# Adaptive layer norm transformer layer with causal attention and routed experts

A Trainium2 kernel in raw Bass, and a series of changes to it. Each change is traced through the code, then its result is given.

The kernel runs one program per engine, each looping over the 8 batch items, and orders the programs only by counting semaphores. For every item it normalises and modulates the tokens, splits queries and keys into bf16 parts that SP stacks by DMA, and runs causal attention in 12 steps of 8 exponential units. It then adds the gated projection, normalises again, routes each token to two experts, and sums 12 feed-forward units into `norm`. The PSUM buffers `st` and `s1` are used in pairs, while `pv` and `misc` are single banks handed between the tensor, scalar and vector engines by counts such as `raw_ready`, `misc_full` and `o_ready`. Setup values such as `guard` lie in the buffer `probs`, which attention later overwrites.

## The inputs

The reference program's inputs, by name, type and shape:

~~~text
L0_attn_x: float32 [8, 1024, 256]
L0_attn_w_qkv: float32 [256, 768]
L0_attn_w_o: float32 [256, 256]
L0_ffn_w12: float32 [8, 512, 256]
L0_ffn_w3: float32 [8, 256, 256]
L0_ffn_shared_w1: float32 [1024, 256]
L0_ffn_shared_w2: float32 [1024, 256]
L0_ffn_shared_w3: float32 [256, 1024]
L0_ffn_router_w: float32 [8, 256]
L0_ffn_expert_bias: float32 [8]
L0_c: float32 [8, 256]
L0_wmod: float32 [256, 1536]
~~~

## The kernel

This version passes the check below.

~~~python
from contextlib import ExitStack
import concourse.bass as bass
from concourse import mybir
ALU = mybir.AluOpType
ACT = mybir.ActivationFunctionType
AX = mybir.AxisListType
F32 = mybir.dt.float32
BF16 = mybir.dt.bfloat16
P = 128
B, T, D = 8, 1024, 256
NH, HD = 16, 16
NT, NF = T // P, D // P
GH = 4
NG = NH // GH
VW = HD + 1
NE, RH, SH = 8, 256, 1024
NU = SH // RH + NE
NS = SH // RH
EPS = 1e-5
SCALE = 1.0 / 16.0
NEG = -1e30
Q_PART = (0, 0, 1, 0, 1, 2)
K_PART = (0, 1, 0, 2, 1, 0)
KS = HD * len(Q_PART)
SHIFT = 2
CHUNKS = []
for q0, nq, order in ((0, 512, (0, 1, 3, 2)), (512, 256, (0, 1, 2, 3, 4, 5)), (768, 256, (0, 1, 2, 3, 4, 5, 6, 7))):
    at, pieces = 0, []
    for kt in order:
        first = max(0, kt * P - q0)
        pieces.append((kt, first, nq - first, at))
        at += nq - first
    CHUNKS.append((q0, nq, pieces, at))
PTW = max(c[3] for c in CHUNKS)
NC = len(CHUNKS)
STEPS = NG * NC
UNITS = 2 * GH
DIAG = (((0, 512, 3), (896, 512, 1)), ((1024, 256, 2),), ((1536, 256, 2),))
MAXCH = [(qt, 0, (qt + 1) * P, True, qt) for qt in range(4)]
for qt in range(4, NT):
    MAXCH += [(qt, 0, 512, False, NT + qt - 4), (qt, 512, (qt + 1) * P - 512, True, qt)]
NM = len(MAXCH)
S1_UNITS = 20
ST_LN1, ST_QK, ST_V, ST_ATT = 0, NF, NF + NG, NF + NG + 2
ST_OT = ST_ATT + STEPS * UNITS
ST_OP = ST_OT + NF
ST_LN2 = ST_OP + 2
ST_FFN = ST_LN2 + NF
ST_USES = ST_FFN + NU * 4
S1_FFN = NG * GH * NM
S1_USES = S1_FFN + NU * NT
MISC = ["max0", "out0", "max1", "out1", "out2", "out3", "max2", "out4", "out5", "out6", "max3",
        "out7", "out8", "out9", "out10", "out11", "router"]
MISC_AT = {name: i for i, name in enumerate(MISC)}
MISC_USES = len(MISC)
MASKS = sum(len(d) for d in DIAG) * GH * NG
DVE_STEPS = 56
POOL_SET = 8 + NE
DVE_SETUP = 8
def adaln_layer(nc, x, w_qk, w_v, w_o, ffn_w, router_w, bias, c_t, w_mod, out):
    assert ST_USES % 2 == 0 and S1_USES % 2 == 0 and STEPS % 2 == 0
    gates_dram = nc.dram_tensor("gates", [B, 2 * D], F32).ap()
    x_v = x.rearrange("b (t p) d -> b p t d", p=P)
    out_v = out.rearrange("b (t p) d -> b p t d", p=P)
    with ExitStack() as ctx:
        def sb(name, shape, dt):
            return ctx.enter_context(nc.sbuf_tensor(name, shape, dt))
        def psum(name, shape, dt):
            return ctx.enter_context(nc.psum_tensor(name, shape, dt))
        def sem(name):
            return ctx.enter_context(nc.semaphore(name))
        probs = sb("probs", [P, 2, GH * PTW], F32)
        q_stack = sb("q_stack", [P, NG, GH, T], BF16)
        k_stack = sb("k_stack", [P, NG, GH, T], BF16)
        x_sb = sb("x_sb", [P, NT, D], F32)
        norm = sb("norm", [P, NT, D], F32)
        feat = sb("feat", [P, NF, T], F32)
        v_sb = sb("v_sb", [P, NT, NH * VW + 16], F32)
        o_tok = sb("o_tok", [P, NT, D], F32)
        small = sb("small", [P, 1024], F32)
        wqk_sb = sb("wqk_sb", [P, NG, NF, P], F32)
        wv_sb = sb("wv_sb", [P, NF, D], F32)
        wo_sb = sb("wo_sb", [P, NF, D], F32)
        rw_sb = sb("rw_sb", [P, NF, NE], F32)
        ffn_sb = sb("ffn_sb", [P, 2, NF * 2 * RH + 2 * D], F32)
        gates = sb("gates_sb", [P, 2, D], F32)
        mask = sb("mask", [P, 512], BF16)
        junk = sb("junk", [P, 2, 512], BF16)
        ident = sb("ident", [P, P], F32)
        ident_b = sb("ident_b", [P, P], BF16)
        max_part = sb("max_part", [P, GH, NT + 4], F32)
        max_bf = sb("max_bf", [P, NT, SHIFT, GH], BF16)
        l_inv = sb("l_inv", [P, 4 * GH], F32)
        stats = sb("stats", [P, NT, 6], F32)
        mean_var = sb("mean_var", [P, NT, 2], F32)
        rstd = sb("rstd", [P, 3, NT], F32)
        mod_t = sb("mod_t", [P, B, 8], F32)
        mod_col = sb("mod_col", [P, 8], F32)
        bias_sb = sb("bias_sb", [P, NE], F32)
        desc = sb("desc", [P, NE], F32)
        score = sb("score", [P, NT, NE], F32)
        choice = sb("choice", [P, NT, NE], F32)
        hot = sb("hot", [P, 2, NT, NE], F32)
        peak = sb("peak", [P, NT], F32)
        gate = sb("gate", [P, NU, NT], F32)
        eps = sb("eps", [P, 1], F32)
        flat = probs[:, :, :].rearrange("p a n -> p (a n)")
        wmod_sb = flat[:, 0:NF * 6 * D].rearrange("p (f n) -> p f n", f=NF)
        mod_sb = flat[0:B, 4096:4096 + 6 * D]
        guard = flat[0:B, 6144:6144 + 4 * D].rearrange("p (a m n) -> p a m n", a=2, m=2)
        ct_sb = flat[:, 8192:8192 + NF * B]
        silu_c = flat[:, 8448:8448 + NF * B].rearrange("p (f b) -> p f b", f=NF)
        parts = [probs[:, 0, g * 1536:(g + 1) * 1536].bitcast(BF16).rearrange("p (a n) -> p a n", a=3) for g in range(NG)]
        rest = [probs[:, 1, g * T:(g + 1) * T] for g in range(NG)]
        o_raw = small[:, 0:512]
        shift_rows = small[0:SHIFT * GH, 512:1024].bitcast(BF16)
        silu_h = small[:, :].rearrange("p (a n) -> p a n", a=2)
        hidden = o_tok[:, :, :].rearrange("p t d -> p (t d)").rearrange("p (s h n) -> p s h n", s=2, h=2)
        w_up = [ffn_sb[:, s, 0:NF * 2 * RH].rearrange("p (f n) -> p f n", f=NF) for s in range(2)]
        w_down = [ffn_sb[:, s, NF * 2 * RH:].rearrange("p (h n) -> p h n", h=2) for s in range(2)]
        st = [psum(f"st{i}", [P, 1024], F32) for i in range(2)]
        s1 = [psum(f"s1_{i}", [P, 512], F32) for i in range(2)]
        pv = psum("pv", [P, 512], F32)
        misc = psum("misc", [P, 512], F32)
        misc_b = misc[:, :].bitcast(BF16)
        weights_in = sem("weights_in")
        pool_set = sem("pool_set")
        x_in, gates_in, out_done, gates_stored = sem("x_in"), sem("gates_in"), sem("out_done"), sem("gates_stored")
        ffn_in = [sem(f"ffn_in{s}") for s in range(2)]
        stacked = [sem(f"stacked{g}") for g in range(NG)]
        shift_in = sem("shift_in")
        st_full, s1_full, pv_full, misc_full = sem("st_full"), sem("s1_full"), sem("pv_full"), sem("misc_full")
        s1_free, scaled = sem("s1_free"), sem("scaled")
        dve_step, waits_apart = sem("dve_step"), sem("waits_apart")
        var_ready, std_ready, norm_ready = sem("var_ready"), sem("std_ready"), sem("norm_ready")
        feat_ready, mod_ready = sem("feat_ready"), sem("mod_ready")
        part0_ready, rest_ready, part1_ready, part2_ready = sem("part0"), sem("rest"), sem("part1"), sem("part2")
        v_ready, max_ready, rows_ready = sem("v_ready"), sem("max_ready"), sem("rows_ready")
        exp_done, masked = sem("exp_done"), sem("masked")
        raw_ready, o_ready, x2_ready = sem("raw_ready"), sem("o_ready"), sem("x2_ready")
        score_ready, gate_ready, sum_zero = sem("score_ready"), sem("gate_ready"), sem("sum_zero")
        silu_ready, hidden_ready, out_ready = sem("silu"), sem("hidden_ready"), sem("out_ready")
        c_ready, guard_ready = sem("c_ready"), sem("guard_ready")
        block = ctx.enter_context(nc.Block())
        def apart(engine):
            engine.sem_inc(waits_apart, 1)
        def s1_quota(u):
            return min(GH * NM, GH * NM * u // S1_UNITS)
        @block.sync
        def _(sp):
            loads = ((ct_sb, c_t), (wmod_sb, w_mod), (wqk_sb[:, :, :, :], w_qk), (wv_sb[:, :, :], w_v),
                     (wo_sb[:, :, :], w_o), (rw_sb[:, :, :], router_w), (bias_sb[:, :], bias))
            for dst, src in loads:
                sp.dma_start(dst, src).then_inc(weights_in, 16)
            sp.wait_ge(guard_ready, 1)
            sp.dma_start(gates_dram, guard[:, 0, :, :]).then_inc(gates_stored, 16)
            sp.wait_ge(gates_stored, 16)
            with sp.Fori(0, B) as b:
                sp.wait_ge(out_ready, b)
                sp.dma_start(x_sb[:, :, :], x_v[bass.ds(b, 1)].rearrange("o p t d -> (o p) t d")).then_inc(x_in, 16)
                sp.dma_start(gates[:, :, :].rearrange("p m n -> p (m n)"),
                             gates_dram[bass.ds(b, 1), :].to_broadcast([P, 2 * D])).then_inc(gates_in, 16)
                for g in range(NG):
                    sp.wait_ge(part2_ready, b * NG + g + 1)
                    for i in range(len(Q_PART)):
                        rows = slice(HD * i, HD * i + HD)
                        sp.dma_start(q_stack[rows, g, :, :], parts[g][0:64, Q_PART[i], :]).then_inc(stacked[g], 16)
                        sp.dma_start(k_stack[rows, g, :, :], parts[g][64:128, K_PART[i], :]).then_inc(stacked[g], 16)
                for g in range(NG):
                    sp.wait_ge(rows_ready, b * NG + g + 1)
                    sp.dma_start(q_stack[KS:KS + SHIFT, g, :, :], shift_rows).then_inc(shift_in, 16)
                for s in range(2):
                    sp.dma_start(ffn_sb[:, s, :], ffn_w[s]).then_inc(ffn_in[s], 16)
                with sp.Fori(1, NU // 2) as up:
                    for s in range(2):
                        sp.wait_ge(s1_free, b * S1_USES + up * (2 * NT) + (4 + S1_FFN + (s - 1) * NT))
                        sp.dma_start(ffn_sb[:, s, :], ffn_w[bass.ds(up * 2 + s, 1)].rearrange("o p n -> (o p) n")).then_inc(ffn_in[s], 16)
                sp.wait_ge(out_ready, b + 1)
                sp.dma_start(out_v[bass.ds(b, 1)].rearrange("o p t d -> (o p) t d"), norm[:, :, :]).then_inc(out_done, 16)
            sp.wait_ge(out_done, 16 * B)
        @block.gpsimd
        def _(pool):
            gp = nc.gpsimd
            gp.memset(ident[:, :], 0.0).then_inc(pool_set, 1)
            gp.memset(mask[:, :], 0.0).then_inc(pool_set, 1)
            gp.memset(v_sb[:, :, :], 1.0).then_inc(pool_set, 1)
            gp.memset(gate[:, :, :], 1.0).then_inc(pool_set, 1)
            gp.memset(eps[:, :], EPS).then_inc(pool_set, 1)
            for e in range(NE):
                gp.memset(desc[:, e:e + 1], float(NE - e)).then_inc(pool_set, 1)
            pool.wait_ge(pool_set, 5 + NE)
            gp.affine_select(ident[:, :], ident[:, :], [[-1, P]], ALU.not_equal, 1.0, 0, 1).then_inc(pool_set, 1)
            gp.affine_select(mask[:, 384:512], mask[:, 384:512], [[-1, P]], ALU.is_ge, NEG, 0, 1).then_inc(pool_set, 1)
            pool.wait_ge(pool_set, 7 + NE)
            gp.tensor_copy(ident_b[:, :], ident[:, :]).then_inc(pool_set, 1)
            with pool.Fori(0, B) as b:
                for g in range(NG):
                    pool.wait_ge(part1_ready, b * NG + g + 1)
                    gp.tensor_tensor(parts[g][:, 2, :], rest[g], parts[g][:, 1, :], ALU.subtract).then_inc(part2_ready, 1)
                for n in range(STEPS):
                    c = n % NC
                    for j in range(GH):
                        pool.wait_ge(exp_done, b * STEPS * UNITS + n * UNITS + 2 * j + 2)
                        apart(pool)
                        row = probs[:, n % 2, j * PTW:(j + 1) * PTW]
                        for at, step, k in DIAG[c]:
                            v = row[:, at:at + step * (k - 1) + P].rearrange("p (m n) -> p m n", n=P)[:, 0::step // P, :]
                            gp.affine_select(v, v, [[0, k], [1, P]], ALU.is_ge, 0.0, 0, -1).then_inc(masked, 1)
                pool.wait_ge(st_full, b * ST_USES + ST_LN2 + NF)
                apart(pool)
                gp.memset(norm[:, :, :], 0.0).then_inc(sum_zero, 1)
        @block.scalar
        def _(act):
            sc = nc.scalar
            act.wait_ge(weights_in, 16 * 7)
            sc.activation(silu_c.rearrange("p f b -> p (f b)"), ct_sb, ACT.Silu).then_inc(c_ready, 1)
            act.wait_ge(pool_set, POOL_SET)
            def norm_std(b, k):
                act.wait_ge(var_ready, b * 2 + k + 1)
                sc.activation(rstd[:, 0, :], mean_var[:, :, 1], ACT.Sqrt, bias=eps[:, 0:1]).then_inc(std_ready, 1)
            def modulate(b, k):
                for f in range(NF):
                    u = (ST_LN1, ST_LN2)[k] + f
                    act.wait_ge(st_full, b * ST_USES + u + 1)
                    sc.activation(feat[:, f, :], st[u % 2][:, :], ACT.Identity, bias=mod_col[:, 4 * k + f:4 * k + f + 1],
                                  scale=mod_col[:, 4 * k + 2 + f:4 * k + 3 + f]).then_inc(feat_ready, 1)
            def shift_copy(b, g):
                act.wait_ge(misc_full, b * MISC_USES + MISC_AT[f"max{g}"] + 1)
                if g >= 1:
                    act.wait_ge(shift_in, (b * NG + g) * 16)
                sc.activation(shift_rows, misc_b[0:SHIFT * GH, :], ACT.Copy).then_inc(rows_ready, 1)
            def raw_copy(b, n):
                nq = CHUNKS[n % NC][1]
                act.wait_ge(pv_full, b * STEPS + n + 1)
                if n >= 1:
                    act.wait_ge(misc_full, b * MISC_USES + MISC_AT[f"out{n - 1}"] + 1)
                sc.activation(o_raw[:, 0:nq], pv[:, 0:nq], ACT.Copy).then_inc(raw_ready, 1)
            def exps(b, n, u):
                c, j, t = n % NC, u // 2, u % 2
                w = (1024, CHUNKS[c][3] - 1024)[t]
                use = ST_ATT + n * UNITS + u
                act.wait_ge(st_full, b * ST_USES + use + 1)
                at = j * PTW + 1024 * t
                sc.activation(probs[:, n % 2, at:at + w], st[use % 2][:, 0:w], ACT.Exp, scale=SCALE).then_inc(exp_done, 1)
            with act.Fori(0, B) as b:
                norm_std(b, 0)
                act.wait_ge(mod_ready, b + 4)
                modulate(b, 0)
                for i in range(NG + 1):
                    if i < NG:
                        use = ST_QK + i
                        act.wait_ge(st_full, b * ST_USES + use + 1)
                        sc.activation(parts[i][:, 0, :], st[use % 2][:, :], ACT.Copy).then_inc(part0_ready, 1)
                    if i >= 1:
                        act.wait_ge(rest_ready, b * NG + i)
                        sc.activation(parts[i - 1][:, 1, :], rest[i - 1], ACT.Copy).then_inc(part1_ready, 1)
                shift_copy(b, 0)
                for g in range(NG):
                    act.wait_ge(stacked[g], (b + 1) * 16 * 2 * len(Q_PART))
                for n in range(STEPS):
                    if n >= 2:
                        act.wait_ge(pv_full, b * STEPS + n - 1)
                    for u in range(UNITS):
                        exps(b, n, u)
                    if n >= 1:
                        raw_copy(b, n - 1)
                    if n % NC == NC - 1 and n // NC + 1 < NG:
                        shift_copy(b, n // NC + 1)
                raw_copy(b, STEPS - 1)
                for f in range(NF):
                    use = ST_OT + f
                    act.wait_ge(st_full, b * ST_USES + use + 1)
                    sc.activation(feat[:, f, :], st[use % 2][:, :], ACT.Copy).then_inc(feat_ready, 1)
                norm_std(b, 1)
                modulate(b, 1)
                act.wait_ge(misc_full, b * MISC_USES + MISC_AT["router"] + 1)
                sc.activation(score[:, :, :].rearrange("p t e -> p (t e)"), misc[:, 0:NT * NE], ACT.Sigmoid).then_inc(score_ready, 1)
                with act.Fori(0, NU) as u:
                    for k in range(4):
                        act.wait_ge(st_full, b * ST_USES + u * 4 + (ST_FFN + k + 1))
                        sc.activation(silu_h[:, k % 2, :], st[(ST_FFN + k) % 2][:, 0:512], ACT.Silu).then_inc(silu_ready, 1)
        @block.vector
        def _(dve):
            vec = nc.vector
            count = [0, 0]
            def chain(ins, base):
                count[0] += 1
                ins.then_inc(dve_step, 1)
                dve.wait_ge(dve_step, base + count[0])
            vec.memset(k_stack[KS:KS + SHIFT, :, :, :], 1.0).then_inc(dve_step, 1)
            count[0] += 1
            for k in range(3):
                dve.wait_ge(s1_full, k + 1)
                vec.tensor_copy(mod_sb[:, k * 512:(k + 1) * 512], s1[k % 2][0:B, :]).then_inc(s1_free, 1)
            dve.wait_ge(s1_free, 3)
            for m, idx in ((0, 2), (1, 5)):
                g = mod_sb[:, idx * D:(idx + 1) * D]
                chain(vec.tensor_scalar(guard[:, 0, m, :], g, 0.0, 2.0, ALU.is_ge, ALU.mult), 0)
                vec.scalar_tensor_tensor(guard[:, 1, m, :], g, -1.0, g, ALU.mult, ALU.max).then_inc(dve_step, 1)
                count[0] += 1
                chain(vec.tensor_scalar(guard[:, 0, m, :], guard[:, 0, m, :], -1.0, None, ALU.add), 0)
                ins = vec.scalar_tensor_tensor(guard[:, 0, m, :], guard[:, 1, m, :], 0.25, guard[:, 0, m, :], ALU.max, ALU.mult)
                if m == 0:
                    chain(ins, 0)
                else:
                    ins.then_inc(guard_ready, 1)
            dve.wait_ge(s1_full, 4)
            mt = mod_t[:, :, :].rearrange("p b k -> p k b")
            ps = s1[1][:, 0:8 * B].rearrange("p (k b) -> p k b", k=8)
            for i, add, done in ((0, 0.0, mod_ready), (2, 1.0, mod_ready), (4, 0.0, mod_ready), (6, 1.0, s1_free)):
                vec.tensor_scalar(mt[:, i:i + 2, :], ps[:, i:i + 2, :], add, None, ALU.add).then_inc(done, 1)
            dve.wait_ge(s1_free, 4)
            assert count[0] == DVE_SETUP, count[0]
            def layernorm(b, k, base):
                for t in range(NT):
                    vec.bn_stats(stats[:, t, :], x_sb[:, t, :]).then_inc(dve_step, 1)
                    count[0] += 1
                dve.wait_ge(dve_step, base + count[0])
                apart(dve)
                for t in range(NT):
                    ins = vec.bn_aggr(mean_var[:, t, :], stats[:, t, :])
                ins.then_inc(var_ready, 1)
                dve.wait_ge(std_ready, b * 2 + k + 1)
                chain(vec.reciprocal(rstd[:, 1, :], rstd[:, 0, :]), base)
                chain(vec.scalar_tensor_tensor(rstd[:, 2, :], mean_var[:, :, 0], -1.0, rstd[:, 1, :], ALU.mult, ALU.mult), base)
                for t in range(NT):
                    vec.tensor_scalar(norm[:, t, :], x_sb[:, t, :], rstd[:, 1, t:t + 1], rstd[:, 2, t:t + 1],
                                      ALU.mult, ALU.add).then_inc(norm_ready, 1)
            def maxima(b, g, i0, i1):
                for i in range(i0, i1):
                    j, (qt, k0, nk, masked_, col) = i // NM, MAXCH[i % NM]
                    use = g * GH * NM + i
                    dve.wait_ge(s1_full, b * S1_USES + 4 + use + 1)
                    dve.wait_ge(s1_free, b * S1_USES + 4 + use - 1)
                    to = max_part[:, j, col:col + 1]
                    if masked_:
                        apart(dve)
                        vec.tensor_tensor_reduce(junk[:, use % 2, 0:nk], s1[use % 2][:, 0:nk], mask[:, 512 - nk:512], 1.0, NEG,
                                                 ALU.add, ALU.max, to).then_inc(s1_free, 1)
                    else:
                        vec.tensor_reduce(to, s1[use % 2][:, 0:nk], AX.X, ALU.max).then_inc(s1_free, 1)
            def shifts(b, g, base):
                dve.wait_ge(s1_free, b * S1_USES + 4 + (g + 1) * GH * NM)
                hi = max_part[:, :, 4:NT]
                chain(vec.tensor_tensor(hi, hi, max_part[:, :, NT:NT + 4], ALU.max), base)
                m = max_part[:, :, 0:NT]
                parts_of = [max_bf[:, :, a, :].rearrange("p t j -> p j t") for a in range(SHIFT)]
                chain(vec.tensor_scalar(parts_of[0], m, -1.0, None, ALU.mult), base)
                vec.scalar_tensor_tensor(parts_of[1], m, -1.0, parts_of[0], ALU.mult, ALU.subtract).then_inc(max_ready, 1)
            def normalise(b, n, base):
                c = n % NC
                q0, nq = CHUNKS[c][:2]
                k = nq // P * GH
                dve.wait_ge(misc_full, b * MISC_USES + MISC_AT[f"out{n}"] + 1)
                o = misc[:, 0:k * 32].rearrange("p (k n) -> p k n", k=k)
                chain(vec.reciprocal(l_inv[:, 0:k], o[:, :, HD]), base)
                h0 = n // NC * GH * HD
                to = o_tok[:, q0 // P:(q0 + nq) // P, h0:h0 + GH * HD].rearrange("p t (j d) -> p t j d", j=GH)
                vec.tensor_tensor(to, o[:, :, 0:HD].rearrange("p (t j) d -> p t j d", j=GH),
                                  l_inv[:, 0:k].rearrange("p (t j) -> p t j", j=GH).unsqueeze(3).to_broadcast([P, nq // P, GH, HD]),
                                  ALU.mult).then_inc(o_ready, 1)
            def hide(b, u, k):
                dve.wait_ge(silu_ready, b * NU * 4 + u * 4 + (k + 1))
                use = ST_FFN + k
                vec.tensor_tensor(hidden[:, k // 2, k % 2, :], silu_h[:, k % 2, :], st[use % 2][:, 512:1024], ALU.mult)\
                   .then_inc(hidden_ready, 1)
            def add_up(b, u, c):
                for t in range(4):
                    use = S1_FFN + c * 4 + t
                    dve.wait_ge(s1_full, b * S1_USES + u * NT + (4 + use + 1))
                    tile = c * 4 + t
                    vec.scalar_tensor_tensor(norm[:, tile, :], s1[use % 2][:, 0:D], gate[:, bass.ds(u, 1), tile],
                                             norm[:, tile, :], ALU.mult, ALU.add).then_inc(s1_free, 1)
            dve.wait_ge(pool_set, POOL_SET)
            with dve.Fori(0, B) as b:
                count[0] = 0
                base = b * DVE_STEPS + DVE_SETUP
                dve.wait_ge(x_in, (b + 1) * 16)
                vec.tensor_copy(mod_col[:, :], mod_t[:, bass.ds(b, 1), :].rearrange("p o k -> p (o k)")).then_inc(mod_ready, 1)
                dve.wait_ge(out_done, b * 16)
                layernorm(b, 0, base)
                for g in range(NG):
                    use = ST_QK + g
                    dve.wait_ge(part0_ready, b * NG + g + 1)
                    vec.tensor_tensor(rest[g], st[use % 2][:, :], parts[g][:, 0, :], ALU.subtract).then_inc(rest_ready, 1)
                for h in range(2):
                    use = ST_V + h
                    dve.wait_ge(st_full, b * ST_USES + use + 1)
                    for t in range(4):
                        to = v_sb[:, 4 * h + t, 0:NH * VW].rearrange("p (h d) -> p h d", d=VW)[:, :, 0:HD]
                        vec.tensor_copy(to, st[use % 2][:, t * D:(t + 1) * D].rearrange("p (h d) -> p h d", d=HD)).then_inc(v_ready, 1)
                maxima(b, 0, 0, GH * NM)
                shifts(b, 0, base)
                for n in range(STEPS):
                    g, c = n // NC, n % NC
                    for u in range(UNITS):
                        if g + 1 < NG:
                            maxima(b, g + 1, s1_quota(c * UNITS + u), s1_quota(c * UNITS + u + 1))
                        if u == 2 and n >= 2:
                            normalise(b, n - 2, base)
                    if c == NC - 1 and g + 1 < NG:
                        shifts(b, g + 1, base)
                normalise(b, STEPS - 2, base)
                normalise(b, STEPS - 1, base)
                dve.wait_ge(gates_in, (b + 1) * 16)
                for h in range(2):
                    use = ST_OP + h
                    dve.wait_ge(st_full, b * ST_USES + use + 1)
                    y = o_tok[:, 4 * h:4 * h + 4, :]
                    vec.tensor_tensor(y, st[use % 2][:, :].rearrange("p (t d) -> p t d", d=D),
                                      gates[:, 0, :].unsqueeze(1).to_broadcast([P, 4, D]), ALU.mult).then_inc(scaled, 1)
                    dve.wait_ge(scaled, b * 2 + h + 1)
                    chain(vec.tensor_tensor(x_sb[:, 4 * h:4 * h + 4, :], x_sb[:, 4 * h:4 * h + 4, :], y, ALU.add), base)
                layernorm(b, 1, base)
                dve.wait_ge(score_ready, b + 1)
                def wide(a):
                    return a.unsqueeze(2).to_broadcast([P, NT, NE])
                chain(vec.tensor_tensor(choice[:, :, :], score[:, :, :], bias_sb[:, :].unsqueeze(1).to_broadcast([P, NT, NE]), ALU.add), base)
                for r in range(2):
                    chain(vec.tensor_reduce(peak[:, :], choice[:, :, :], AX.X, ALU.max), base)
                    chain(vec.tensor_tensor(hot[:, r, :, :], choice[:, :, :], wide(peak[:, :]), ALU.is_equal), base)
                    chain(vec.tensor_tensor(hot[:, r, :, :], hot[:, r, :, :], desc[:, :].unsqueeze(1).to_broadcast([P, NT, NE]), ALU.mult), base)
                    chain(vec.tensor_reduce(peak[:, :], hot[:, r, :, :], AX.X, ALU.max), base)
                    chain(vec.tensor_tensor(hot[:, r, :, :], hot[:, r, :, :], wide(peak[:, :]), ALU.is_equal), base)
                    if r == 0:
                        chain(vec.scalar_tensor_tensor(choice[:, :, :], hot[:, 0, :, :], NEG, choice[:, :, :], ALU.mult, ALU.add), base)
                chain(vec.tensor_tensor(hot[:, 0, :, :], hot[:, 0, :, :], hot[:, 1, :, :], ALU.add), base)
                vec.tensor_tensor(gate[:, NS:NU, :].rearrange("p e t -> p t e"), hot[:, 0, :, :], score[:, :, :], ALU.mult).then_inc(gate_ready, 1)
                dve.wait_ge(gate_ready, b + 1)
                dve.wait_ge(sum_zero, b + 1)
                hide(b, 0, 0)
                hide(b, 0, 1)
                with dve.Fori(0, NU - 1) as u:
                    hide(b, u, 2)
                    hide(b, u, 3)
                    add_up(b, u, 0)
                    hide(b, u + 1, 0)
                    hide(b, u + 1, 1)
                    add_up(b, u, 1)
                hide(b, NU - 1, 2)
                hide(b, NU - 1, 3)
                add_up(b, NU - 1, 0)
                add_up(b, NU - 1, 1)
                dve.wait_ge(s1_free, (b + 1) * S1_USES + 4)
                chain(vec.tensor_tensor(norm[:, :, :], norm[:, :, :], gates[:, 1, :].unsqueeze(1).to_broadcast([P, NT, D]), ALU.mult), base)
                vec.tensor_tensor(norm[:, :, :], norm[:, :, :], x_sb[:, :, :], ALU.add).then_inc(out_ready, 1)
                dve.wait_ge(out_ready, b + 1)
                assert count[0] == DVE_STEPS, count[0]
        @block.tensor
        def _(pe):
            mm = nc.tensor.matmul
            pe.wait_ge(c_ready, 1)
            pe.wait_ge(pool_set, POOL_SET)
            for k in range(3):
                if k >= 2:
                    pe.wait_ge(s1_free, k - 1)
                for f in range(NF):
                    last = mm(s1[k % 2][0:B, :], silu_c[:, f, :], wmod_sb[:, f, k * 512:(k + 1) * 512], start=(f == 0), stop=(f == NF - 1))
                last.then_inc(s1_full, 1)
            pe.wait_ge(s1_free, 3)
            for i, idx in enumerate((0, 1, 3, 4)):
                for f in range(NF):
                    k = 2 * i + f
                    last = nc.tensor.transpose(s1[1][:, k * B:(k + 1) * B], mod_sb[:, idx * D + f * P:idx * D + (f + 1) * P], ident[0:B, 0:B])
            last.then_inc(s1_full, 1)
            def st_use(b, use):
                old = use - 2
                if old < 0:
                    pe.wait_ge(hidden_ready, b * NU * 4)
                elif old < ST_QK:
                    pe.wait_ge(feat_ready, b * 3 * NF + old + 1)
                elif old < ST_V:
                    pe.wait_ge(rest_ready, b * NG + old - ST_QK + 1)
                elif old < ST_ATT:
                    pe.wait_ge(v_ready, b * NT + 4 * (old - ST_V) + 4)
                elif old < ST_OT:
                    pe.wait_ge(exp_done, b * STEPS * UNITS + old - ST_ATT + 1)
                elif old < ST_OP:
                    pe.wait_ge(feat_ready, b * 3 * NF + NF + old - ST_OT + 1)
                elif old < ST_LN2:
                    pe.wait_ge(scaled, b * 2 + old - ST_OP + 1)
                else:
                    pe.wait_ge(feat_ready, b * 3 * NF + 2 * NF + old - ST_LN2 + 1)
                return st[use % 2]
            def misc_use(b, name):
                before = MISC[MISC_AT[name] - 1]
                if name == MISC[0]:
                    pe.wait_ge(score_ready, b)
                elif before.startswith("max"):
                    pe.wait_ge(rows_ready, b * NG + int(before[3:]) + 1)
                else:
                    pe.wait_ge(o_ready, b * STEPS + int(before[3:]) + 1)
            def turn(b, src, first, ready, need):
                for f in range(NF):
                    to = st_use(b, first + f)
                    for t in range(NT):
                        pe.wait_ge(ready, need(t))
                        last = nc.tensor.transpose(to[:, t * P:(t + 1) * P], src[:, t, f * P:(f + 1) * P], ident[:, :])
                    last.then_inc(st_full, 1)
            def max_rows(b, g, i0, i1):
                for i in range(i0, i1):
                    j, (qt, k0, nk, _, _) = i // NM, MAXCH[i % NM]
                    use = g * GH * NM + i
                    pe.wait_ge(s1_free, b * S1_USES + 4 + use - 1)
                    mm(s1[use % 2][:, 0:nk], q_stack[0:KS, g, j, qt * P:(qt + 1) * P], k_stack[0:KS, g, j, k0:k0 + nk],
                       start=True, stop=True).then_inc(s1_full, 1)
            def max_turn(b, g):
                pe.wait_ge(max_ready, b * NG + g + 1)
                misc_use(b, f"max{g}")
                for qt in range(NT):
                    last = nc.tensor.transpose(misc_b[0:SHIFT * GH, qt * P:(qt + 1) * P],
                                               max_bf[:, qt, :, :].rearrange("p a j -> p (a j)"), ident_b[:, :])
                last.then_inc(misc_full, 1)
            def scores(b, n, u):
                g, c, j, t = n // NC, n % NC, u // 2, u % 2
                q0, nq, pieces, _ = CHUNKS[c]
                to = st_use(b, ST_ATT + n * UNITS + u)
                for kt, first, w, at in pieces:
                    if at // 1024 == t:
                        last = mm(to[:, at % 1024:at % 1024 + w], k_stack[0:KS + SHIFT, g, j, kt * P:(kt + 1) * P],
                                  q_stack[0:KS + SHIFT, g, j, q0 + first:q0 + nq], start=True, stop=True)
                last.then_inc(st_full, 1)
            def values(b, n, k0, k1):
                g, c = n // NC, n % NC
                _, nq, pieces, _ = CHUNKS[c]
                tiles = sorted(pieces)
                if k0 == 0:
                    pe.wait_ge(exp_done, b * STEPS * UNITS + (n + 1) * UNITS)
                    pe.wait_ge(masked, b * MASKS + sum(len(DIAG[i % NC]) * GH for i in range(n + 1)))
                    pe.wait_ge(raw_ready, b * STEPS + n)
                for kt, first, w, at in tiles[k0:k1]:
                    for j in range(GH):
                        h = (g * GH + j) * VW
                        last = mm(pv[32 * j:32 * j + 32, first:nq], v_sb[:, kt, h:h + 32],
                                  probs[:, n % 2, j * PTW + at:j * PTW + at + w], start=(kt == 0), stop=(kt == len(tiles) - 1))
                if k1 >= len(tiles):
                    last.then_inc(pv_full, 1)
            def turn_out(b, n):
                nq = CHUNKS[n % NC][1]
                pe.wait_ge(raw_ready, b * STEPS + n + 1)
                misc_use(b, f"out{n}")
                for t in range(nq // P):
                    last = nc.tensor.transpose(misc[:, t * P:(t + 1) * P], o_raw[:, t * P:(t + 1) * P], ident[:, :])
                last.then_inc(misc_full, 1)
            def up(b, u, c, s, first=False):
                for h in range(2):
                    k = 2 * c + h
                    use = ST_FFN + k
                    if first and k < 2:
                        st_use(b, use)
                    else:
                        pe.wait_ge(hidden_ready, b * NU * 4 + u * 4 + (k - 1))
                    for m in range(2):
                        for f in range(NF):
                            last = mm(st[use % 2][:, 512 * m:512 * m + 512], w_up[s][:, f, m * RH + h * P:m * RH + (h + 1) * P],
                                      feat[:, f, c * 512:(c + 1) * 512], start=(f == 0), stop=(f == NF - 1))
                    last.then_inc(st_full, 1)
            def down(b, u, c, s):
                pe.wait_ge(hidden_ready, b * NU * 4 + u * 4 + (2 * c + 2))
                for t in range(4):
                    use = S1_FFN + c * 4 + t
                    pe.wait_ge(s1_free, b * S1_USES + u * NT + (4 + use - 1))
                    for h in range(2):
                        last = mm(s1[use % 2][:, 0:D], hidden[:, c, h, t * P:(t + 1) * P], w_down[s][:, h, :], start=(h == 0), stop=(h == 1))
                    last.then_inc(s1_full, 1)
            with pe.Fori(0, B) as b:
                turn(b, norm, ST_LN1, norm_ready, lambda t: b * 2 * NT + t + 1)
                pe.wait_ge(feat_ready, b * 3 * NF + NF)
                for g in range(NG):
                    to = st_use(b, ST_QK + g)
                    for c in range(2):
                        for f in range(NF):
                            last = mm(to[:, c * 512:(c + 1) * 512], wqk_sb[:, g, f, :], feat[:, f, c * 512:(c + 1) * 512],
                                      start=(f == 0), stop=(f == NF - 1))
                    last.then_inc(st_full, 1)
                for h in range(2):
                    to = st_use(b, ST_V + h)
                    for t in range(4):
                        for f in range(NF):
                            last = mm(to[:, t * D:(t + 1) * D], feat[:, f, (4 * h + t) * P:(4 * h + t + 1) * P], wv_sb[:, f, :],
                                      start=(f == 0), stop=(f == NF - 1))
                    last.then_inc(st_full, 1)
                pe.wait_ge(stacked[0], (b + 1) * 16 * 2 * len(Q_PART))
                max_rows(b, 0, 0, GH * NM)
                max_turn(b, 0)
                pe.wait_ge(v_ready, (b + 1) * NT)
                for n in range(STEPS):
                    g, c = n // NC, n % NC
                    if c == 0:
                        pe.wait_ge(shift_in, (b * NG + g + 1) * 16)
                        if g + 1 < NG:
                            pe.wait_ge(stacked[g + 1], (b + 1) * 16 * 2 * len(Q_PART))
                    for u in range(UNITS):
                        scores(b, n, u)
                        if g + 1 < NG:
                            max_rows(b, g + 1, s1_quota(c * UNITS + u), s1_quota(c * UNITS + u + 1))
                        if u == 1 and n >= 2:
                            turn_out(b, n - 2)
                        if u >= 2 and n >= 1:
                            k = len(CHUNKS[(n - 1) % NC][2])
                            values(b, n - 1, k * (u - 2) // 6, k * (u - 1) // 6)
                    if c == NC - 1 and g + 1 < NG:
                        max_turn(b, g + 1)
                values(b, STEPS - 1, 0, NT)
                turn_out(b, STEPS - 2)
                turn_out(b, STEPS - 1)
                turn(b, o_tok, ST_OT, o_ready, lambda t: (b + 1) * STEPS)
                pe.wait_ge(feat_ready, b * 3 * NF + 2 * NF)
                for h in range(2):
                    to = st_use(b, ST_OP + h)
                    for t in range(4):
                        for f in range(NF):
                            last = mm(to[:, t * D:(t + 1) * D], feat[:, f, (4 * h + t) * P:(4 * h + t + 1) * P], wo_sb[:, f, :],
                                      start=(f == 0), stop=(f == NF - 1))
                    last.then_inc(st_full, 1)
                turn(b, norm, ST_LN2, norm_ready, lambda t: b * 2 * NT + NT + t + 1)
                pe.wait_ge(feat_ready, (b + 1) * 3 * NF)
                misc_use(b, "router")
                for t in range(NT):
                    for f in range(NF):
                        last = mm(misc[:, t * NE:(t + 1) * NE], feat[:, f, t * P:(t + 1) * P], rw_sb[:, f, :], start=(f == 0), stop=(f == NF - 1))
                last.then_inc(misc_full, 1)
                pe.wait_ge(ffn_in[0], (b * (NU // 2) + 1) * 16)
                up(b, 0, 0, 0, first=True)
                with pe.Fori(0, NU // 2 - 1) as pair:
                    for s in range(2):
                        u = pair * 2 + s
                        up(b, u, 1, s)
                        down(b, u, 0, s)
                        pe.wait_ge(ffn_in[1 - s], b * (NU // 2) * 16 + pair * 16 + (16 if s == 0 else 32))
                        up(b, u + 1, 0, 1 - s)
                        down(b, u, 1, s)
                u = NU - 2
                up(b, u, 1, 0)
                down(b, u, 0, 0)
                pe.wait_ge(ffn_in[1], (b + 1) * (NU // 2) * 16)
                up(b, u + 1, 0, 1)
                down(b, u, 1, 0)
                up(b, u + 1, 1, 1)
                down(b, u + 1, 0, 1)
                down(b, u + 1, 1, 1)
def kernel(**inputs):
    import numpy as np
    import concourse.bacc as bacc
    from concourse.bass_utils import run_bass_kernel_spmd
    a = {n[3:]: np.asarray(v) for n, v in inputs.items()}
    tight = np.ascontiguousarray
    qkv = a["attn_w_qkv"].reshape(NF, P, NG, GH, 3, HD)
    w_qk = tight(qkv[:, :, :, :, 0:2].transpose(1, 2, 0, 4, 5, 3)).reshape(P, NG, NF, P)
    w_v = tight(qkv[:, :, :, :, 2].transpose(1, 0, 2, 3, 4)).reshape(P, NF, D)
    w_o = tight(a["attn_w_o"].reshape(NF, P, D).transpose(1, 0, 2))
    def unit(w1, w2, w3):
        w_up = np.concatenate([w1, w2], 0).reshape(2 * RH, NF, P).transpose(2, 1, 0).reshape(P, -1)
        w_down = w3.reshape(D, 2, P).transpose(2, 1, 0).reshape(P, -1)
        return np.concatenate([w_up, w_down], 1)
    units = [unit(a["ffn_shared_w1"][h:h + RH], a["ffn_shared_w2"][h:h + RH], a["ffn_shared_w3"][:, h:h + RH]) for h in range(0, SH, RH)]
    units += [unit(a["ffn_w12"][e, :RH], a["ffn_w12"][e, RH:], a["ffn_w3"][e]) for e in range(NE)]
    arrays = {
        "x": tight(a["attn_x"]),
        "w_qk": w_qk, "w_v": w_v, "w_o": w_o,
        "ffn_w": tight(np.stack(units)),
        "router_w": tight(a["ffn_router_w"].reshape(NE, NF, P).transpose(2, 1, 0)),
        "bias": tight(np.broadcast_to(a["ffn_expert_bias"], (P, NE))),
        "c_t": tight(a["c"].reshape(B, NF, P).transpose(2, 1, 0)).reshape(P, NF * B),
        "w_mod": tight(a["wmod"].reshape(NF, P, 6 * D).transpose(1, 0, 2)),
    }
    nc = bacc.Bacc("TRN2", target_bir_lowering=False, num_devices=1)
    args = {n: nc.dram_tensor(n, v.shape, mybir.dt.from_np(v.dtype), kind="ExternalInput").ap() for n, v in arrays.items()}
    args["out"] = nc.dram_tensor("out", (B, T, D), F32, kind="ExternalOutput").ap()
    adaln_layer(nc, **args)
    r = run_bass_kernel_spmd(nc, [arrays], core_ids=[0])
    return r.results[0]["out"]
~~~

## The check

Each version is built for the chip and then run in the instruction-level simulator with its race detector on. The run must end, and the outputs must be finite and agree with the reference within bounds. A version can fail by a data race (a PSUM bank conflict among them), a semaphore race, a deadlock, NaN or inf, wrong values, a read of memory that it has not written, or a refusal by the build. The simulator fills memory that was never written with NaN and refuses most reads of bytes that still belong to an earlier tile.

## Change 1, to the kernel above

~~~diff
--- before.py
+++ after.py
@@ -125,7 +125,7 @@
         misc_b = misc[:, :].bitcast(BF16)
         weights_in = sem("weights_in")
         pool_set = sem("pool_set")
-        x_in, gates_in, out_done, gates_stored = sem("x_in"), sem("gates_in"), sem("out_done"), sem("gates_stored")
+        x_in, gates_in, out_done = sem("x_in"), sem("gates_in"), sem("out_done")
         ffn_in = [sem(f"ffn_in{s}") for s in range(2)]
         stacked = [sem(f"stacked{g}") for g in range(NG)]
         shift_in = sem("shift_in")
@@ -153,10 +153,10 @@
             for dst, src in loads:
                 sp.dma_start(dst, src).then_inc(weights_in, 16)
             sp.wait_ge(guard_ready, 1)
-            sp.dma_start(gates_dram, guard[:, 0, :, :]).then_inc(gates_stored, 16)
-            sp.wait_ge(gates_stored, 16)
+            sp.dma_start(gates_dram, guard[:, 0, :, :]).then_inc(out_done, 16)
+            sp.wait_ge(out_done, 16)
             with sp.Fori(0, B) as b:
-                sp.wait_ge(out_ready, b)
+                sp.wait_ge(out_ready, b + 1)
                 sp.dma_start(x_sb[:, :, :], x_v[bass.ds(b, 1)].rearrange("o p t d -> (o p) t d")).then_inc(x_in, 16)
                 sp.dma_start(gates[:, :, :].rearrange("p m n -> p (m n)"),
                              gates_dram[bass.ds(b, 1), :].to_broadcast([P, 2 * D])).then_inc(gates_in, 16)
@@ -175,9 +175,9 @@
                     for s in range(2):
                         sp.wait_ge(s1_free, b * S1_USES + up * (2 * NT) + (4 + S1_FFN + (s - 1) * NT))
                         sp.dma_start(ffn_sb[:, s, :], ffn_w[bass.ds(up * 2 + s, 1)].rearrange("o p n -> (o p) n")).then_inc(ffn_in[s], 16)
-                sp.wait_ge(out_ready, b + 1)
+                sp.wait_ge(out_ready, b + 2)
                 sp.dma_start(out_v[bass.ds(b, 1)].rearrange("o p t d -> (o p) t d"), norm[:, :, :]).then_inc(out_done, 16)
-            sp.wait_ge(out_done, 16 * B)
+            sp.wait_ge(out_done, 16 * (B + 1))
         @block.gpsimd
         def _(pool):
             gp = nc.gpsimd
@@ -287,6 +287,8 @@
                 count[0] += 1
                 ins.then_inc(dve_step, 1)
                 dve.wait_ge(dve_step, base + count[0])
+            for s in (out_ready, hidden_ready, score_ready, raw_ready):
+                dve.sem_inc(s, 1)
             vec.memset(k_stack[KS:KS + SHIFT, :, :, :], 1.0).then_inc(dve_step, 1)
             count[0] += 1
             for k in range(3):
@@ -377,7 +379,7 @@
                 base = b * DVE_STEPS + DVE_SETUP
                 dve.wait_ge(x_in, (b + 1) * 16)
                 vec.tensor_copy(mod_col[:, :], mod_t[:, bass.ds(b, 1), :].rearrange("p o k -> p (o k)")).then_inc(mod_ready, 1)
-                dve.wait_ge(out_done, b * 16)
+                dve.wait_ge(out_done, (b + 1) * 16)
                 layernorm(b, 0, base)
                 for g in range(NG):
                     use = ST_QK + g
@@ -412,7 +414,7 @@
                     dve.wait_ge(scaled, b * 2 + h + 1)
                     chain(vec.tensor_tensor(x_sb[:, 4 * h:4 * h + 4, :], x_sb[:, 4 * h:4 * h + 4, :], y, ALU.add), base)
                 layernorm(b, 1, base)
-                dve.wait_ge(score_ready, b + 1)
+                dve.wait_ge(score_ready, b + 2)
                 def wide(a):
                     return a.unsqueeze(2).to_broadcast([P, NT, NE])
                 chain(vec.tensor_tensor(choice[:, :, :], score[:, :, :], bias_sb[:, :].unsqueeze(1).to_broadcast([P, NT, NE]), ALU.add), base)
@@ -444,7 +446,7 @@
                 dve.wait_ge(s1_free, (b + 1) * S1_USES + 4)
                 chain(vec.tensor_tensor(norm[:, :, :], norm[:, :, :], gates[:, 1, :].unsqueeze(1).to_broadcast([P, NT, D]), ALU.mult), base)
                 vec.tensor_tensor(norm[:, :, :], norm[:, :, :], x_sb[:, :, :], ALU.add).then_inc(out_ready, 1)
-                dve.wait_ge(out_ready, b + 1)
+                dve.wait_ge(out_ready, b + 2)
                 assert count[0] == DVE_STEPS, count[0]
         @block.tensor
         def _(pe):
@@ -466,7 +468,7 @@
             def st_use(b, use):
                 old = use - 2
                 if old < 0:
-                    pe.wait_ge(hidden_ready, b * NU * 4)
+                    pe.wait_ge(hidden_ready, b * NU * 4 + 1)
                 elif old < ST_QK:
                     pe.wait_ge(feat_ready, b * 3 * NF + old + 1)
                 elif old < ST_V:
@@ -485,7 +487,7 @@
             def misc_use(b, name):
                 before = MISC[MISC_AT[name] - 1]
                 if name == MISC[0]:
-                    pe.wait_ge(score_ready, b)
+                    pe.wait_ge(score_ready, b + 1)
                 elif before.startswith("max"):
                     pe.wait_ge(rows_ready, b * NG + int(before[3:]) + 1)
                 else:
@@ -527,7 +529,7 @@
                 if k0 == 0:
                     pe.wait_ge(exp_done, b * STEPS * UNITS + (n + 1) * UNITS)
                     pe.wait_ge(masked, b * MASKS + sum(len(DIAG[i % NC]) * GH for i in range(n + 1)))
-                    pe.wait_ge(raw_ready, b * STEPS + n)
+                    pe.wait_ge(raw_ready, b * STEPS + n + 1)
                 for kt, first, w, at in tiles[k0:k1]:
                     for j in range(GH):
                         h = (g * GH + j) * VW
@@ -537,7 +539,7 @@
                     last.then_inc(pv_full, 1)
             def turn_out(b, n):
                 nq = CHUNKS[n % NC][1]
-                pe.wait_ge(raw_ready, b * STEPS + n + 1)
+                pe.wait_ge(raw_ready, b * STEPS + n + 2)
                 misc_use(b, f"out{n}")
                 for t in range(nq // P):
                     last = nc.tensor.transpose(misc[:, t * P:(t + 1) * P], o_raw[:, t * P:(t + 1) * P], ident[:, :])
@@ -549,14 +551,14 @@
                     if first and k < 2:
                         st_use(b, use)
                     else:
-                        pe.wait_ge(hidden_ready, b * NU * 4 + u * 4 + (k - 1))
+                        pe.wait_ge(hidden_ready, b * NU * 4 + u * 4 + k)
                     for m in range(2):
                         for f in range(NF):
                             last = mm(st[use % 2][:, 512 * m:512 * m + 512], w_up[s][:, f, m * RH + h * P:m * RH + (h + 1) * P],
                                       feat[:, f, c * 512:(c + 1) * 512], start=(f == 0), stop=(f == NF - 1))
                     last.then_inc(st_full, 1)
             def down(b, u, c, s):
-                pe.wait_ge(hidden_ready, b * NU * 4 + u * 4 + (2 * c + 2))
+                pe.wait_ge(hidden_ready, b * NU * 4 + u * 4 + (2 * c + 3))
                 for t in range(4):
                     use = S1_FFN + c * 4 + t
                     pe.wait_ge(s1_free, b * S1_USES + u * NT + (4 + use - 1))
~~~

The change counts the gates store on `out_done`, gives `out_ready`, `hidden_ready`, `score_ready` and `raw_ready` an initial vector-engine increment, and raises waits on these semaphores by one step. Two things are to be checked: whether every wait on the five semaphores names the count its producer reaches, and whether the initial increments of `raw_ready` and `score_ready` are ordered before the scalar engine's increments.

`out_done` takes 16 from the gates store and 16 from each of 8 outputs; `dve.wait_ge(out_done, (b + 1) * 16)` asks for the store and b outputs, and the closing wait asks for 144, the sum. `out_ready` stands at 1 + b when iteration b opens, as `sp.wait_ge(out_ready, b + 1)` names. `hidden_ready` gains 48 per iteration on top of 1; `up` asks for the initial one and hides 0 to k - 2, `down` for it and hides 0 to 2c + 1. `turn_out` asks for the initial one and copies 0 to n, `values` for copies 0 to n - 1. `score_ready` is asked for b and b + 1 Sigmoids. Every count is reached.

The four `dve.sem_inc(s, 1)` stand first on the vector queue, in front of any wait. The scalar engine reaches `raw_copy` and the Sigmoid only behind `act.wait_ge(var_ready, b * 2 + k + 1)`, and `var_ready` comes from a `bn_aggr` issued after those four. The initial 1 is in place before the scalar engine adds to either semaphore.

Verdict: it passes the check.

Result: the version passed the check.

## Change 2, on top of change 1

~~~diff
--- before.py
+++ after.py
@@ -468,7 +468,7 @@
             def st_use(b, use):
                 old = use - 2
                 if old < 0:
-                    pe.wait_ge(hidden_ready, b * NU * 4 + 1)
+                    pe.wait_ge(hidden_ready, b * NU * 4)
                 elif old < ST_QK:
                     pe.wait_ge(feat_ready, b * 3 * NF + old + 1)
                 elif old < ST_V:
@@ -487,7 +487,7 @@
             def misc_use(b, name):
                 before = MISC[MISC_AT[name] - 1]
                 if name == MISC[0]:
-                    pe.wait_ge(score_ready, b + 1)
+                    pe.wait_ge(score_ready, b)
                 elif before.startswith("max"):
                     pe.wait_ge(rows_ready, b * NG + int(before[3:]) + 1)
                 else:
~~~

The change lowers by one the `hidden_ready` wait in the `old < 0` branch of `st_use` and the `score_ready` wait for `max0` in `misc_use`. Two things are to be checked: whether the previous iteration's last `hide` has read `st` before `turn` overwrites it, and whether the previous iteration's Sigmoid has read `misc` before `max_turn` overwrites it.

`NU` is 12, so each iteration makes 48 hides, and `hidden_ready` stands at 48b + 1 once b iterations are done. The wait for 48b accepts one hide fewer. The tensor engine's previous iteration, however, closed with `down(b, u + 1, 1, 1)` for unit 11, whose wait names 48(b - 1) + 44 + 5, which is 48b + 1. That engine has therefore already waited for the last hide before it reaches `turn`, and `st` has been read. At b = 0 there is no earlier hide.

`score_ready` stands at 1 + b after b iterations, so a wait for b leaves out the newest Sigmoid. Before it, `max_turn` passes `pe.wait_ge(max_ready, b * NG + g + 1)`, which for `max0` needs the increment from `shifts(b, 0, base)`. The vector engine issues that only after its previous iteration passed `dve.wait_ge(score_ready, b + 2)`, there b + 1: the initial one and b Sigmoids. The Sigmoid has finished with `misc` before the tensor engine writes it.

Verdict: it passes the check.

Result: the version passed the check.

## Change 3, on top of change 1

~~~diff
--- before.py
+++ after.py
@@ -539,7 +539,7 @@
                     last.then_inc(pv_full, 1)
             def turn_out(b, n):
                 nq = CHUNKS[n % NC][1]
-                pe.wait_ge(raw_ready, b * STEPS + n + 2)
+                pe.wait_ge(raw_ready, b * STEPS + n + 1)
                 misc_use(b, f"out{n}")
                 for t in range(nq // P):
                     last = nc.tensor.transpose(misc[:, t * P:(t + 1) * P], o_raw[:, t * P:(t + 1) * P], ident[:, :])
~~~

The change lowers the `raw_ready` wait in `turn_out` by one, while the initial increment of `raw_ready` stays. Two things are to be checked: whether `raw_copy` of step `n` has written `o_raw` before each in-loop `turn_out(b, n - 2)` transposes that step's data, and whether the same holds for `turn_out(b, STEPS - 1)` after the loop.

`raw_ready` starts at 1 and gains one per `raw_copy`. For `turn_out(b, n)` the wait `b * STEPS + n + 1` is met by the initial one, 12b older copies and copies 0 to n - 1; copy n is not counted. Take b = 0 and step 2, unit 1, where `turn_out(b, 0)` asks for 1, present since setup. The `scores` call before it waits through `st_use` for 16 in `exp_done`, the last exponential of step 1. The scalar queue places `raw_copy(b, 0)` directly behind that exponential. `misc_use(b, "out0")` asks for `rows_ready` 1, which `shift_copy(b, 0)` gave before any exponential. Nothing orders the write of `o_raw` before the transposes read it, so they race in `small`.

After the loop, `turn_out(b, STEPS - 1)` asks for 12b + 12, which is the initial one, the older copies and copies 0 to 10. Its `misc_use` asks for the `o_ready` of step 10, which does not depend on copy 11. That place is open too, but step 2 is reached first.

Verdict: it fails with a data race.

Result: the version failed with a data race.

~~~text
RaceCondition: Single-core race (core 0)
READ(small) without proper synchronization with prior op WRITE(small) which is Activation instruction #30, but this READ is only synchronized with Activation instructions through #29.
Prior Instruction I-658 : ACT Activation wait:S[pv_full]>=R[Activation_tmp_655] out=[dt.float32@small_set:[[1024, 128], [1, 512]]] in=[dt.float32@pv_set:[[512, 128], [1, 512]], 0, 1, 0] func=ActivationFunctionType.Copy  update:S[raw_ready]++1
Current Instruction I-3467 :  PE Matmult wait:S[rows_ready]>=R[PE_tmp_2903] out=[dt.float32@misc_set:[[512, 128], [1, 128]]] in=[dt.float32@ident_set:[[128, 128], [1, 128]], dt.float32@small_set:[[1024, 128], [1, 128]]] start_tensor_calc=True stop_tensor_calc=True is_transpose=True tile_size=(128, 128) tile_position=(0, 0) 
  Fil
~~~
